# A change to a kernel

A Trainium2 kernel in raw Bass. Each change is traced through the code before it is run; then its result is given, and at the end why.

## The inputs

From the reference program:

~~~python
kernel_name = 'mk_xattn_ffn_d2_seqx_r8_beb0a2'
~~~

The reference program's inputs, by name, type and shape:

~~~text
x: float32 [16, 128, 256]
ctx_512: float32 [16, 128, 64]
L0_ffn_classifier_w: float32 [12, 256]
L0_ffn_e_score_correction_bias: float32 [12]
L0_ffn_gate_w: float32 [8, 128, 256]
L0_ffn_up_w: float32 [8, 128, 256]
L0_ffn_down_w: float32 [8, 256, 128]
L1_xattn_Wq: float32 [2048, 256]
L1_xattn_w_kc_q: float32 [16, 128, 192]
L1_xattn_w_kc_kv: float32 [16, 128, 64]
L1_xattn_W_qr: float32 [16, 192, 64]
L1_xattn_W_kr: float32 [16, 64, 64]
L1_xattn_Wo: float32 [256, 2048]
L1_ffn_w_gate: float32 [1024, 256]
L1_ffn_w_up: float32 [1024, 256]
L1_ffn_w_down: float32 [256, 1024]
~~~

## The kernel

This version passes the check below. Parts that the changes do not touch are left out, as marked.

~~~python
from contextlib import ExitStack
import concourse.bass as bass
import numpy as np
from concourse import mybir
F32 = mybir.dt.float32
F32R = mybir.dt.float32r
BF16 = mybir.dt.bfloat16
U32 = mybir.dt.uint32
ALU = mybir.AluOpType
ACT = mybir.ActivationFunctionType
AX = mybir.AxisListType
B, S, E = 16, 128, 256
CE = 64
EPS = 1e-5
HALVES = E // 128
GROUPS = B // 4
PRODUCTS = ((0, 0), (0, 1), (1, 0))
KV, G, D = 8, 4, 8
# ... lines 19 to 22 left out
VCOLS = KV * (D + 1)
EXPERTS, ZERO, INTER = 8, 4, 128
ROUTES = EXPERTS + ZERO
# ... lines 26 to 31 stand in the diff
CHUNK, MX_STEPS = 3 * 128, SCALE_STEPS + 5
def wait(engine, semaphore, value):
    if isinstance(value, int) and value <= 0:
        return
    engine.wait_ge(semaphore, value)
def inside(n, count):
    return not isinstance(n, int) or 0 <= n < count
def spread(ap, axis, count):
    v = ap.unsqueeze(axis)
    shape = list(v.shape)
    shape[axis] = count
    return v.to_broadcast(shape)
def run_of(ap, j, count=4):
    return ap.rearrange("p (j b) s -> p j b s", b=count)[:, j, :, :]
def load_stage(nc, m, d):
    with ExitStack() as scope:
        sem = lambda name: scope.enter_context(nc.semaphore(name))
# ... lines 49 to 54 left out
        def _(sp):
            for i in range(4):
                sp.dma_start(m.x[:, 4 * i:4 * i + 4, :], d["x"][:, 4 * i:4 * i + 4, :]).then_inc(x_loaded[i], 16)
            sp.dma_start(m.wraw[:, 0:2048].rearrange("p (k n) -> p k n", k=HALVES), d["gate"]).then_inc(m.experts_loaded, 16)
            sp.dma_start(m.wraw[:, 2048:4096].rearrange("p (k n) -> p k n", k=HALVES), d["up"]).then_inc(m.experts_loaded, 16)
# ... lines 60 to 77 left out
        def _(dve):
# ... lines 79 to 83 left out
            for i in range(4):
                dve.wait_ge(kt_hi, i + 1)
                rows = slice(KV4 * D, 2 * KV4 * D)
# ... lines 87 to 103 left out
def grouped_attention(nc, m):
    scale = float(D) ** -0.5
    with ExitStack() as scope:
        sb = lambda name, shape, dt=F32: scope.enter_context(nc.sbuf_tensor(name, shape, dt))
        sem = lambda name: scope.enter_context(nc.semaphore(name))
# ... lines 109 to 113 left out
        negmax = [sb(f"negmax{i}", [S, G, KV]) for i in range(2)]
        pt = [sb(f"pt{i}", [S, G * S]) for i in range(2)]
# ... lines 116 to 118 left out
        bank = lambda k: m.bank(k)
# ... lines 120 to 127 left out
        scored, max_made, max_turned = sem("scored"), sem("max_made"), sem("max_turned")
        max_kept = [sem(f"max_kept{i}") for i in range(2)]
        scored_t, exp_made, weighted = sem("scored_t"), sem("exp_made"), sem("weighted")
        out_kept, out_turned, normed, rec_made, x_made, parts_made, stats_made, var_made = (
            sem(n) for n in ("out_kept", "out_turned", "normed", "rec_made", "x_made", "parts_made1", "stats_made1", "var_made1"))
        block = scope.enter_context(nc.Block())
        def steps(engine, body, last=lambda: None):
            body(-1, 1)
            body(0, 0)
            body(1, 1)
            with engine.Fori(1, B // 2 - 1) as i:
                body(2 * i, 0)
                body(2 * i + 1, 1)
            body(B - 2, 0)
            body(B - 1, 1)
            last()
            body(B, 0)
            body(B + 1, 1)
# ... lines 146 to 293 left out
        def _(pool):
# ... lines 295 to 323 left out
            pool.tensor_copy(m.routes[:, 0, :, :], m.routes_raw[:, :, :]).then_inc(routes_hi, 1)
# ... lines 325 to 334 left out
def turn_rows(nc, m, routes=False):
    with ExitStack() as scope:
        sb = lambda name, shape, dt=F32: scope.enter_context(nc.sbuf_tensor(name, shape, dt))
        sem = lambda name: scope.enter_context(nc.semaphore(name))
        tag = "e" if routes else "l"
        y = [sb(f"y_rows_{tag}{i}", [S, 2, E]) for i in range(2)]
        y_ps = [m.ps[:, i, :].rearrange("p (k b s) -> p k b s", k=HALVES, b=2) for i in range(2)]
        logit_ps = m.ps[:, 2, :]
        pair = lambda part, n: m.yt[:, part, :, :, :].rearrange("p k (n b) s -> p n k b s", b=2)[:, n, :, :, :]
        y_made, y_turned, y_hi, y_lo = (sem(f"t{tag}_{n}") for n in ("y_made", "y_turned", "y_hi", "y_lo"))
        logits_made, logits_kept = sem(f"t{tag}_logits_made"), sem(f"t{tag}_logits_kept")
        block = scope.enter_context(nc.Block())
        def steps(engine, body):
            body(0)
            with engine.Fori(1, GROUPS) as j:
                body(j)
            body(GROUPS)
        @block.tensor
        def _(pe):
            def body(j):
# ... lines 355 to 363 left out
                if routes and inside(j - 1, GROUPS):
                    pe.wait_ge(y_lo, 2 * j)
                    wait(pe, logits_kept, j - 1)
# ... lines 367 to 371 left out
                    t.then_inc(logits_made, 1)
# ... lines 373 to 406 left out
        self.total, self.best = sb("r_total", [S, B]), sb("r_best", [S, B])
        self.e, self.biased, self.number, self.first, self.second = (
            sb(f"r_{name}", [S, B, ROUTES]) for name in ("e", "biased", "number", "first", "second"))
def choose_routes(dve, m, r, then):
    big = 1e30
# ... lines 412 to 429 left out
def routed_experts(nc, m, d):
    with ExitStack() as scope:
        sb = lambda name, shape, dt=F32: scope.enter_context(nc.sbuf_tensor(name, shape, dt))
        sem = lambda name: scope.enter_context(nc.semaphore(name))
        N = 4 * S
        UNITS = GROUPS * EXPERTS
        LO = 32
        WROWS = LO + EXPERTS
        r = RouteTables(sb)
        factor, offset = sb("r_factor", [S, B]), sb("r_offset", [S, B])
        weights = sb("r_weights", [S, B, WROWS])
# ... lines 441 to 450 left out
        scale, inverse = sb("mx_scale", [128, CHUNK // MX]), sb("mx_inverse", [128, CHUNK // MX])
# ... lines 452 to 456 left out
        logits_turned, route, centred, exp_made = sem("logits_turned"), sem("route"), sem("centred"), sem("route_exp")
# ... lines 458 to 461 left out
        weight_spread, h_made, h_hi, h_lo, down_made = (sem(n) for n in ("e_weight", "e_h", "e_h_hi", "e_h_lo", "e_down"))
        x_made, parts_made, stats_made, var_made = (sem(n) for n in ("e_x", "e_parts", "e_stats", "e_var"))
# ... lines 464 to 466 left out
            sem(f"mx_{n}") for n in ("step", "divided", "made", "turned", "kept"))
        block = scope.enter_context(nc.Block())
        def steps(engine, step, routes=lambda: None):
            def group(j):
                for x in range(EXPERTS):
                    step(EXPERTS * j + x, j, x)
                    if isinstance(j, int) and x == 0:
                        routes()
            group(0)
            with engine.Fori(1, GROUPS) as j:
                group(j)
            for x in range(3):
                step(UNITS + x, GROUPS, x)
# ... lines 480 to 487 left out
            def load(c2, j, buf):
                wait(sp, mx_made, 2 * c2 - 2)
                sp.dma_start(raw[buf][:, :, :], d["mx"][c2, :, :, :]).then_inc(mx_loaded[buf], 16)
# ... lines 491 to 555 left out
            def step(u, j, x):
                par, old = x % 2, 1 - x % 2
                if inside(u, UNITS):
                    act.wait_ge(gate_made, u + 1)
                    wait(act, gated_made, u - 1)
                    act.activation(tanh[par][:, :], gate_ps[par], ACT.Tanh, scale=0.5).then_inc(tanh_made, 1)
                if inside(u - 1, UNITS):
                    act.wait_ge(h_made, u)
                    wait(act, down_made, u - 2)
                    act.activation(ht[old][:, 0, :], h[old][:, :], ACT.Copy).then_inc(h_hi, 1)
                if x % 2 == 0 and inside(u - 2, UNITS):
                    c = 4 * j + x // 2
                    act.wait_ge(mx_turned, c)
                    act.activation(m.wq[:, :, :].rearrange("p i (c n) -> p c i n", n=128)[:, c - 1, :, :],
                                   mx_ps.rearrange("p (i n) -> p i n", i=3), ACT.Copy).then_inc(mx_kept, 1)
# ... lines 571 to 574 left out
        def _(dve):
# ... lines 576 to 627 left out
            def quantise(u, j, x):
                c, w = 4 * j + x // 2, raw[(x // 4) % 2][:, (x // 2) % 2, :]
                then = lambda k, instruction: mx_then(instruction, c, k, SCALE_STEPS)
                big = 1.5 * 2.0 ** 22
# ... lines 632 to 652 left out
        def _(pool):
# ... lines 654 to 666 left out
            def step(u, j, x):
                old = 1 - x % 2
                if inside(u, UNITS) and 0 < x < ROTARY_STEPS:
                    pool.wait_ge(rotated, ROTARY_STEPS * j + x)
                if inside(u - 1, UNITS):
                    pool.wait_ge(h_hi, u)
                    pool.tensor_tensor(ht[old][:, 1, :], h[old][:, :], ht[old][:, 0, :].bitcast(F32),
                                       ALU.subtract).then_inc(h_lo, 1)
                if inside(u, UNITS):
                    c, chunk = 4 * j + x // 2, raw[(x // 4) % 2][:, (x // 2) % 2, :].rearrange("p (n c) -> p n c", c=MX)
                    if x % 2 == 0:
                        pool.wait_ge(mx_step, MX_STEPS * c + SCALE_STEPS)
                        pool.tensor_tensor(chunk, chunk, spread(inverse[:, :], 2, MX), ALU.mult).then_inc(mx_divided, 1)
                    else:
                        pool.wait_ge(mx_step, MX_STEPS * (c + 1))
                        wait(pool, mx_turned, c - 1)
                        pool.tensor_tensor(quantised[(x // 2) % 2][:, :].rearrange("p (n c) -> p n c", c=MX), chunk,
                                           spread(scale[:, :], 2, MX), ALU.mult).then_inc(mx_made, 1)
                if inside(u, UNITS) and x < ROTARY_STEPS:
                    rotate_context(pool, m, rotated, j, x)
# ... lines 687 to 689 left out
def rotate_context(pool, m, rotated, j, k):
    half = CE // 2
    kvr, kvs, c, kh, kl = (run_of(v[:, :, :], j) for v in (m.kvr, m.kvs, m.c, m.kh, m.kl))
    t, u = run_of(m.ctx_t[:, 0, :, :], j), run_of(m.ctx_t[:, 1, :, :], j)
    if k == 0:
# ... lines 695 to 697 left out
        step = pool.tensor_tensor(kvs[:, :, half:], c[:, :, 0:half], spread(m.kv_sin[:, half:], 1, 4), ALU.mult)
    elif k == 1:
        step = pool.tensor_tensor(kvr, kvr, kvs, ALU.add)
    elif k == 2:
        step = pool.tensor_tensor(t, t, spread(m.kvt_cos[:, :], 1, 4), ALU.mult)
    elif k == 3:
        step = pool.tensor_tensor(u, u, spread(m.kvt_sin[:, :], 1, 4), ALU.mult)
    elif k == 4:
        step = pool.tensor_tensor(t, t, u, ALU.add)
# ... lines 707 to 935 stand in the diff
    then(4, dve.reciprocal(inverse, scale))
def carry(dve, m):
    dve.memset(m.pause[:, :], 0.0)
def feed_forward(nc, m, out):
    UNIT = 2.0 ** -6
    F8 = mybir.dt.float8e4
    with ExitStack() as scope:
        sb = lambda name, shape, dt=F32: scope.enter_context(nc.sbuf_tensor(name, shape, dt))
        sem = lambda name: scope.enter_context(nc.semaphore(name))
        PAIRS = HEADS // 2
# ... lines 946 to 971 left out
            sem(f"f_{n}") for n in ("y_made", "y_step", "y8_made", "yc_made", "yq_made", "yq_turned", "yq_kept"))
        gate_made, up_made, tanh_made, gated_made, h_made = (
            [sem(f"f_{n}{i}") for i in range(2)] for n in ("gate_made", "up_made", "tanh_made", "gated_made", "h_made"))
        h_step, h8_made, hc_made, hq_made, hq_turned, hq_kept = (
            sem(n) for n in ("f_h_step", "f_h8_made", "f_hc_made", "f_hq_made", "f_hq_turned", "f_hq_kept"))
        down_made, x_made, stored = sem("f_down_made"), sem("f_x_made"), sem("f_stored")
        block = scope.enter_context(nc.Block())
        def project_steps(engine, body):
            body(0)
            with engine.Fori(1, GROUPS) as j:
                body(j)
            body(GROUPS)
        def steps(engine, body):
            for n in range(6):
                body(n, n % 2)
            with engine.Fori(3, B // 2) as i:
                body(2 * i, 0)
                body(2 * i + 1, 1)
            for n in range(B, B + 5):
                body(n, n % 2)
        @block.sync
        def _(sp):
            def store(n):
                sp.wait_ge(x_made, n + 1)
                sp.dma_start(out[:, n, :], m.x[:, n, :]).then_inc(stored, 16)
            with sp.Fori(0, B) as n:
                store(n)
            sp.wait_ge(stored, 16 * B)
        @block.tensor
        def _(pe):
            def project(j):
                if inside(j, GROUPS):
                    for s in range(4):
# ... lines 1005 to 1075 left out
        def _(dve):
            def project(j):
                if not inside(j, GROUPS):
                    return
                for i in range(2):
                    dve.wait_ge(projected, 4 * j + 2 * i + 2)
                    pair = m.x[:, :, :].rearrange("p (n b) e -> p n b e", b=2)[:, 2 * j + i, :, :]
# ... lines 1083 to 1157 left out
        def _(pool):
            def pause():
                pool.tensor_tensor(m.pool_pause[:, :], m.minus_half[:, 0:1], m.minus_half[:, 0:1], ALU.add)
            def project(j):
                for s in range(4):
                    if s == (2 if inside(j, GROUPS) else 0) and inside(j - 1, GROUPS):
                        deviations(j - 1)
                    if inside(j, GROUPS):
                        n = 4 * j + s
                        pool.wait_ge(cs_hi, n + 1)
                        pool.tensor_tensor(cs[s % 2][:, 1, :, :],
                                           m.ctxt[:, :, :].rearrange("p k (b s) -> p b k s", s=S)[:, n, :, :],
                                           cs[s % 2][:, 0, :, :].bitcast(F32), ALU.subtract).then_inc(cs_lo, 1)
            def deviations(j):
                pool.wait_ge(stats_made, 4 * j + 4)
                wait(pool, y_made, 4 * j)
                pool.tensor_tensor(var[:, :], mv[:, :, 1], m.eps[:, 0:1].to_broadcast([S, 4]), ALU.add).then_inc(var_made, 1)
                pool.wait_ge(var_made, 2 * j + 1)
                pool.tensor_tensor(rstd[:, :, 0], var[:, :], m.minus_half[:, 0:4], ALU.pow).then_inc(var_made, 1)
            def body(n, par):
                old = 1 - par
                if inside(n - 1, B):
                    pool.wait_ge(hc_made, n)
                    wait(pool, hq_turned, n - 2)
                    pool.tensor_tensor(blocks(hq[old][:, :]), blocks(hc[old][:, :]), spread(hscale[old][:, :], 2, MX),
                                       ALU.mult).then_inc(hq_made, 1)
                if inside(n, B):
# ... lines 1185 to 1187 left out
                    pool.tensor_tensor(blocks(h8[par][:, :]), blocks(h[par][:, :]), spread(hinverse[par][:, :], 2, MX),
                                       ALU.mult, saturate=False).then_inc(h8_made, 1)
            project_steps(pool, project)
            steps(pool, body)
class Memory:
# ... lines 1193 to 1199 stand in the diff
        self.mv = sb("mv", [S, B, 2])
        self.var = sb("var", [S, B])
        self.rstd = sb("rstd", [S, B, 1])
        self.minus_half = sb("minus_half", [S, B])
        self.route_bias = sb("route_bias", [S, ROUTES])
        self.route_number = sb("route_number", [S, ROUTES])
        self.routes_raw = sb("routes_raw", [128, HALVES, ROUTES])
        self.routes = sb("routes", [128, 2, HALVES, ROUTES], F32R)
# ... lines 1208 to 1215 stand in the diff
        self.wq = sb("wq", [128, 3, 2048], BF16)
        self.ps = scope.enter_context(nc.psum_tensor("ps", [128, 6, 512], F32))
        self.ps16 = scope.enter_context(nc.psum_tensor("ps16", [128, 2, 1024], BF16))
    def bank(self, k):
        return self.ps[:, k, :] if k < 6 else self.ps16[:, k - 6, :].bitcast(F32)
def program(nc, d, out):
# ... lines 1222 to 1227 stand in the diff
                m.wraw = sb("wraw", [128, 6144])
                m.ktraw = sb("ktraw", [AROWS, B, 2, S])
# ... lines 1230 to 1233 left out
            m.yt = experts.enter_context(nc.sbuf_tensor("yt_experts", [128, 2, HALVES, B, S], F32R))
            turn_rows(nc, m, routes=True)
            with ExitStack() as context:
                m.ctx_t = context.enter_context(nc.sbuf_tensor("ctx_t", [2 * CE, 2, B, S], F32))
                m.kvs = context.enter_context(nc.sbuf_tensor("kvs", [S, B, CE], F32))
                routed_experts(nc, m, d)
        m.wc = scope.enter_context(nc.sbuf_tensor("wc", [128, 2, HEADS // 2, E], F32R))
        m.ctxt = scope.enter_context(nc.sbuf_tensor("ctxt", [128, HEADS // 2, B * S], F32))
        with ExitStack() as latent:
            m.yt = latent.enter_context(nc.sbuf_tensor("yt_all", [128, 2, HALVES, B, S], F32R))
# ... lines 1244 to 1246 left out
def rotary(dim):
    inverse = np.float32(1.0) / np.float32(10000.0) ** (np.arange(0, dim, 2, dtype=np.float32) / np.float32(dim))
    angle = np.arange(S, dtype=np.float32)[:, None] * inverse[None, :].astype(np.float32)
    return (np.repeat(f(angle.astype(np.float64)).astype(np.float32), 2, axis=1) for f in (np.sin, np.cos))
def shape_constants():
# ... lines 1252 to 1254 left out
            diag[(part * KV4 + k) * D:(part * KV4 + k + 1) * D, :, k] = 1.0
    for half in range(2):
# ... lines 1257 to 1263 stand in the diff
            "kvt_cos": np.concatenate([kv_cos.T, kv_cos.T]), "kvt_sin": np.concatenate([kv_sin.T, kv_sin.T]),
            "ident": np.eye(128, dtype=np.float32), "diag": diag.reshape(AROWS, KV),
            "route_number": np.broadcast_to(np.arange(ROUTES, dtype=np.float32), (S, ROUTES))}
def grouped(a, axis):
# ... lines 1268 to 1272 left out
def laid_out(inputs):
# ... lines 1274 to 1276 left out
    rows = ctx.reshape(B, S, 2, KV4 * D).transpose(3, 0, 2, 1)
    d["ctx_rows"] = np.concatenate([rows, rows, rows, np.ones((KV, B, 2, S), np.float32)])
    for name in ("gate", "up"):
        w = grouped(arrays[f"L0_ffn_{name}_w"], 2)
        d[name] = w.reshape(EXPERTS * INTER, HALVES, 128).transpose(2, 1, 0)
    d["down"] = grouped(arrays["L0_ffn_down_w"], 1).transpose(2, 0, 1)
    d["routes"] = grouped(arrays["L0_ffn_classifier_w"], 1).reshape(ROUTES, HALVES, 128).transpose(2, 1, 0)
    d["route_bias"] = np.broadcast_to(arrays["L0_ffn_e_score_correction_bias"], (S, ROUTES))
# ... lines 1285 to 1293 stand in the diff
    tiles = []
    for name in ("gate", "up", "down"):
# ... lines 1296 to 1314 left out
~~~

## The check

Each version is built for the chip and then run in the instruction-level simulator with its race detector on. The run must end, and the outputs must be finite and agree with the reference within bounds. A version can fail by a data race, a semaphore race, a deadlock, NaN or inf, wrong values, a read of memory that it has not written, or a refusal by the build. The simulator fills memory that was never written with NaN and refuses most reads of bytes that still belong to an earlier tile.

## Change 1, to the kernel above

~~~diff
--- before.py
+++ after.py
@@ -26,6 +26,7 @@
 TOP_SCALE = 1.5
 ROUTE_STEPS, ROTARY_STEPS = 21, 7
 HEADS, CQ, CQH, KDIM = 16, 192, 96, 128
+THIRD = 128 - CQH
 FFN, MX = 1024, 32
 EXPONENT = 0x7F800000
 SCALE_STEPS = 4
@@ -342,7 +343,8 @@
         logit_ps = m.ps[:, 2, :]
         pair = lambda part, n: m.yt[:, part, :, :, :].rearrange("p k (n b) s -> p n k b s", b=2)[:, n, :, :, :]
         y_made, y_turned, y_hi, y_lo = (sem(f"t{tag}_{n}") for n in ("y_made", "y_turned", "y_hi", "y_lo"))
-        logits_made, logits_kept = sem(f"t{tag}_logits_made"), sem(f"t{tag}_logits_kept")
+        if routes:
+            logits_made, logits_kept = sem("logits_made"), sem("logits_kept")
         block = scope.enter_context(nc.Block())
         def steps(engine, body):
             body(0)
@@ -707,229 +709,265 @@
     elif k == 5:
         step = pool.tensor_copy(kh, t)
     elif k == 6:
-        step = pool.tensor_tensor(kl, run_of(m.ctx_t[0:CE, 0, :, :], j), run_of(m.kh[0:CE, :, :], j).bitcast(F32),
-                                  ALU.subtract)
+        step = pool.tensor_tensor(kl, t, kh.bitcast(F32), ALU.subtract)
     step.then_inc(rotated, 1)
 def latent_attention(nc, m, d):
     with ExitStack() as scope:
         sb = lambda name, shape, dt=F32: scope.enter_context(nc.sbuf_tensor(name, shape, dt))
         sem = lambda name: scope.enter_context(nc.semaphore(name))
-        STEPS = HEADS * GROUPS
+        two = lambda name: [sem(f"l_{name}{h}") for h in "AB"]
+        PAIRS, TILES = HEADS // 2, 3
+        STEPS = PAIRS * GROUPS
         N = 4 * S
-        wide = [sb(f"wide{i}", [KDIM, E + CQ + CE + E]) for i in range(2)]
-        narrow = [sb(f"narrow{i}", [CE, CQ + 2 * CE]) for i in range(2)]
-        a = [sb(f"a{i}", [128, 2, HALVES, CQ], F32R) for i in range(2)]
-        b = [sb(f"b{i}", [CQH, 2, 2 * CE]) for i in range(2)]
-        turned = [sb(f"turned{i}", [CQH, 4, N]) for i in range(2)]
-        q = [t[:, 0:2, :] for t in turned]
-        qs = [sb(f"qs{i}", [2 * CE, N], F32R) for i in range(2)]
-        negmax = [sb(f"l_negmax{i}", [S, 4]) for i in range(2)]
-        total = [sb(f"l_total{i}", [S, 4]) for i in range(2)]
-        inverse = [sb(f"l_inverse{i}", [S, 4]) for i in range(2)]
-        p = [sb(f"p{i}", [S, 4, S]) for i in range(2)]
-        pt = [sb(f"l_pt{i}", [S, N]) for i in range(2)]
-        bank = lambda k: m.bank(k)
-        big_ps, q_ps, s_ps = [bank(0)[0:CQH, :], bank(1)[0:CQH, :]], bank(2), [bank(3), bank(4)]
-        pt_ps, ctx_ps, a_ps, bc_ps = bank(5), bank(6), bank(7), bank(7)
-        loaded = [sem(f"l_loaded{i}") for i in range(2)]
-        a_made, b_made, c_made = sem("l_a_made"), sem("l_b_made"), sem("l_c_made")
-        a_hi, a_lo, b_kept, c_hi, c_lo = (sem(n) for n in ("l_a_hi", "l_a_lo", "l_b_kept", "l_c_hi", "l_c_lo"))
-        big = [sem("l_big0"), sem("l_big1")]
-        turned0, turned1 = sem("l_turned0"), sem("l_turned1")
-        q_made, narrowed, q_hi, q_lo = (sem(n) for n in ("l_q_made", "l_narrowed", "l_q_hi", "l_q_lo"))
-        scored, max_made, exp_made, inverted, normed = (
-            sem(n) for n in ("l_scored", "l_max_made", "l_exp_made", "l_inverted", "l_normed"))
-        p_turned, p_kept, ctx_made, ctx_kept = (sem(n) for n in ("l_p_turned", "l_p_kept", "l_ctx_made", "l_ctx_kept"))
+        wide = sb("wide", [KDIM, 2, E + CQ + CE + E])
+        narrow = sb("narrow", [2 * CE, TILES * 128 + 2 * CE])
+        a = [sb(f"a{i}", [128, 2, HALVES, TILES * 128], F32R) for i in range(2)]
+        b = [sb(f"b{i}", [128, TILES, 2 * CE]) for i in range(2)]
+        turned = sb("turned", [128, 2 * TILES, N])
+        q = sb("q", [128, TILES, N])
+        qs = sb("qs", [2 * CE, 2, N], F32R)
+        negmax, total, inverse = (sb(f"l_{n}", [S, 2, 4]) for n in ("negmax", "total", "inverse"))
+        p, pt = sb("p", [S, 2, 4, S]), sb("l_pt", [S, 2, N])
+        tile_ps, q_ps, s_ps = [m.bank(t) for t in range(TILES)], m.bank(3), [m.bank(4), m.bank(5)]
+        pt_ps, ctx_ps, w_ps = [m.bank(6), m.bank(7)], m.bank(6), m.bank(7)
+        hi_rows, lo_rows = [slice(0, CE), slice(CE, 2 * CE)], [slice(CE, 2 * CE), slice(0, CE)]
+        loaded = sem("l_loaded")
+        a_made, a_hi, a_lo, b_made, b_kept, c_made, c_hi, c_lo = (
+            sem(f"l_{n}") for n in ("a_made", "a_hi", "a_lo", "b_made", "b_kept", "c_made", "c_hi", "c_lo"))
+        tile_made, tile_turned = [sem(f"l_tile{t}") for t in range(TILES)], [sem(f"l_turned{t}") for t in range(TILES)]
+        q01_made, q2_made, narrowed = sem("l_q01_made"), sem("l_q2_made"), sem("l_narrowed")
+        q_hi, q_lo, scored, max_made, exp_made, inverted, normed, p_turned, p_kept = (
+            two(n) for n in ("q_hi", "q_lo", "scored", "max_made", "exp_made", "inverted", "normed", "p_turned", "p_kept"))
+        ctx_made, ctx_kept = sem("l_ctx_made"), sem("l_ctx_kept")
         block = scope.enter_context(nc.Block())
-        def steps(engine, step, prepare):
-            def pair(i, last=False):
-                for k in range(2 * GROUPS):
-                    step(2 * GROUPS * i + k, i, k)
-                    if k == 1:
-                        prepare(2 * i + 1, i, 1)
-                    if k == 5 and not last:
-                        prepare(2 * i + 2, i + 1, 0)
-            prepare(0, 0, 0)
-            pair(0)
-            with engine.Fori(1, HEADS // 2 - 1) as i:
-                pair(i)
-            pair(HEADS // 2 - 1, last=True)
-            for k in range(4):
-                step(STEPS + k, None, k)
+        def steps(engine, step, prepare=lambda piece, i, par: None):
+            def pair(i, par, last=False):
+                for j in range(GROUPS):
+                    def extra(position):
+                        if not last and j in (1, 2):
+                            prepare(2 * (j - 1) + position, i + 1, 1 - par)
+                    step(4 * i + j, i, j, par, extra)
+            for piece in range(4):
+                prepare(piece, 0, 0)
+            pair(0, 0)
+            pair(1, 1)
+            with engine.Fori(1, PAIRS // 2 - 1) as k:
+                pair(2 * k, 0)
+                pair(2 * k + 1, 1)
+            pair(PAIRS - 2, 0)
+            pair(PAIRS - 1, 1, last=True)
+            for j in range(2):
+                step(STEPS + j, PAIRS, j, 0, lambda position: None)
         @block.sync
         def _(sp):
-            def load(h, par):
-                wait(sp, c_made, h - 1)
-                sp.dma_start(wide[par][:, :], d["wide"][h, :, :]).then_inc(loaded[par], 16)
-                sp.dma_start(narrow[par][:, :], d["narrow"][h, :, :]).then_inc(loaded[par], 16)
-            load(0, 0)
-            load(1, 1)
-            with sp.Fori(1, HEADS // 2) as i:
-                load(2 * i, 0)
-                load(2 * i + 1, 1)
+            def load(i):
+                wait(sp, b_made, i)
+                wait(sp, c_made, i)
+                sp.dma_start(wide[:, :, :], d["wide"][i, :, :, :]).then_inc(loaded, 16)
+                sp.dma_start(narrow[:, :], d["narrow"][i, :, :]).then_inc(loaded, 16)
+            load(0)
+            with sp.Fori(1, PAIRS) as i:
+                load(i)
         @block.tensor
         def _(pe):
-            def prepare(h, i, par):
-                pe.wait_ge(loaded[par], 32 * i + 32)
-                wait(pe, c_lo, h)
-                w = wide[par]
-                for k in range(HALVES):
-                    t = pe.matmul(a_ps[:, k * CQ:(k + 1) * CQ], w[:, k * 128:(k + 1) * 128], w[:, E:E + CQ],
-                                  start=True, stop=True)
-                t.then_inc(a_made, 1)
-                pe.wait_ge(a_lo, h + 1)
-                for k in range(2):
-                    t = pe.matmul(bc_ps[0:CQH, k * 2 * CE:(k + 1) * 2 * CE], narrow[par][:, k * CQH:(k + 1) * CQH],
-                                  narrow[par][:, CQ:], start=True, stop=True)
-                t.then_inc(b_made, 1)
-                pe.matmul(bc_ps[par * CE:(par + 1) * CE, 256:512], w[:, E + CQ:E + CQ + CE], w[:, E + CQ + CE:],
-                          start=True, stop=True).then_inc(c_made, 1)
-            def step(n, i, k):
-                par = k % 2
+            def prepare(piece, i, par):
+                first = isinstance(i, int) and i == 0
+                if piece < 2:
+                    if piece == 0:
+                        pe.wait_ge(loaded, 32 * i + 32)
+                        wait(pe, b_kept, i)
+                        if not first:
+                            wait(pe, p_kept[1], 4 * (i - 1))
+                    else:
+                        pe.wait_ge(a_lo, 2 * i + 1)
+                    for head in range(2):
+                        wq = wide[:, head, piece * 128:(piece + 1) * 128]
+                        both = w_ps[:, 0:256].rearrange("p (t c) -> p t c", t=2)
+                        cut = slice(0, CQH) if head == 0 else slice(CQH, 128)
+                        width = 2 * CQH if head == 0 else 2 * (128 - CQH)
+                        t = pe.matmul(both[:, :, cut], wq,
+                                      wide[:, head, E:E + width].rearrange("p (t c) -> p t c", t=2), start=True, stop=True)
+                    t = pe.matmul(w_ps[:, 256:384], wq, wide[:, 1, E + width:E + CQ], start=True, stop=True)
+                    t.then_inc(a_made, 1)
+                elif piece == 2:
+                    pe.wait_ge(a_lo, 2 * i + 2)
+                    if not first:
+                        wait(pe, p_kept[1], 4 * (i - 1) + 1)
+                    for head in range(2):
+                        t = pe.matmul(w_ps[head * CE:(head + 1) * CE, 0:E], wide[:, head, E + CQ:E + CQ + CE],
+                                      wide[:, head, E + CQ + CE:], start=True, stop=True)
+                    t.then_inc(c_made, 1)
+                else:
+                    pe.wait_ge(c_lo, i + 1)
+                    for k in range(TILES):
+                        t = pe.matmul(w_ps[:, k * 2 * CE:(k + 1) * 2 * CE], narrow[:, k * 128:(k + 1) * 128],
+                                      narrow[:, TILES * 128:], start=True, stop=True)
+                    t.then_inc(b_made, 1)
+            def tile(n, j, par, k):
+                wait(pe, tile_turned[k], n)
+                for kin in range(HALVES):
+                    for t3, (pa, py) in enumerate(PRODUCTS):
+                        t = pe.matmul(tile_ps[k], a[par][:, pa, kin, k * 128:(k + 1) * 128],
+                                      m.yt[:, py, kin, 4 * j:4 * j + 4, :].rearrange("p b s -> p (b s)"),
+                                      start=(kin == 0 and t3 == 0), stop=(kin == 1 and t3 == 2))
+                t.then_inc(tile_made[k], 1)
+            def step(n, i, j, par, extra):
                 if inside(n, STEPS):
-                    head, j = k // GROUPS, k % GROUPS
                     if j == 0:
-                        pe.wait_ge(a_lo, 2 * i + head + 1)
-                    wait(pe, turned1, n)
-                    for half in range(2):
-                        for kin in range(HALVES):
-                            for t3, (pa, py) in enumerate(((0, 0), (0, 1), (1, 0))):
-                                t = pe.matmul(big_ps[half], a[head][:, pa, kin, half * CQH:(half + 1) * CQH],
-                                              m.yt[:, py, kin, 4 * j:4 * j + 4, :].rearrange("p b s -> p (b s)"),
-                                              start=(kin == 0 and t3 == 0), stop=(kin == 1 and t3 == 2))
-                        t.then_inc(big[half], 1)
+                        pe.wait_ge(a_lo, 2 * i + 2)
+                    tile(n, j, par, 0)
+                    tile(n, j, par, 1)
                 if inside(n - 1, STEPS):
-                    old = 1 - par
-                    head = ((k - 1) % 8) // GROUPS
-                    pe.wait_ge(q_made, n)
-                    if (k - 1) % GROUPS == 0:
-                        pe.wait_ge(b_kept, (n - 1 - (k - 1) % GROUPS) // GROUPS + 1 if isinstance(n, int)
-                                   else 2 * i + head + 1)
-                    wait(pe, q_lo, n - 1)
-                    for half in range(2):
-                        t = pe.matmul(q_ps, b[head][:, half, :], q[old][:, half, :],
-                                      start=(half == 0), stop=(half == 1))
+                    weights = par if j >= 1 else 1 - par
+                    pe.wait_ge(q01_made, n)
+                    if j == 1:
+                        pe.wait_ge(b_kept, i + 1)
+                    pe.wait_ge(q2_made, n)
+                    wait(pe, q_lo[1], n - 1)
+                    for k in range(TILES):
+                        t = pe.matmul(q_ps, b[weights][:, k, :], q[:, k, :], start=(k == 0), stop=(k == TILES - 1))
                     t.then_inc(narrowed, 1)
-                if inside(n - 4, STEPS):
-                    head, j = ((k - 4) % 8) // GROUPS, (k - 4) % GROUPS
-                    pe.wait_ge(p_kept, n - 3)
-                    wait(pe, ctx_kept, n - 4)
-                    for s in range(4):
-                        t = pe.matmul(ctx_ps[head * CE:(head + 1) * CE, s * S:(s + 1) * S], m.kvr[:, 4 * j + s, :],
-                                      pt[par][:, s * S:(s + 1) * S], start=True, stop=True)
+                if inside(n - 2, STEPS):
+                    for head in range(2):
+                        pe.wait_ge(normed[head], n - 1)
+                        if head == 0:
+                            wait(pe, ctx_kept, n - 2)
+                        elif j == 2 and inside(i + 1, PAIRS):
+                            pe.wait_ge(a_lo, 2 * i + 4)
+                        elif j == 3 and inside(i + 1, PAIRS):
+                            pe.wait_ge(b_kept, i + 2)
+                        for s in range(4):
+                            t = pe.transpose(pt_ps[head][:, s * S:(s + 1) * S], p[:, head, s, :], m.ident[:, :])
+                        t.then_inc(p_turned[head], 1)
+                if inside(n, STEPS):
+                    tile(n, j, par, 2)
+                if inside(n - 2, STEPS):
+                    for head in range(2):
+                        pe.wait_ge(p_kept[head], n - 1)
+                        for s in range(4):
+                            t = pe.matmul(ctx_ps[head * CE:(head + 1) * CE, s * S:(s + 1) * S],
+                                          m.kvr[:, 4 * ((j - 2) % GROUPS) + s, :], pt[:, head, s * S:(s + 1) * S],
+                                          start=True, stop=True)
                     t.then_inc(ctx_made, 1)
-                if inside(n - 2, STEPS):
-                    j = (k - 2) % GROUPS
-                    pe.wait_ge(q_lo, n - 1)
-                    wait(pe, exp_made, n - 3)
-                    for s in range(4):
-                        out = s_ps[par][:, s * S:(s + 1) * S]
-                        pe.matmul(out, qs[par][:, s * S:(s + 1) * S], m.kh[:, 4 * j + s, :], start=True, stop=False)
-                        t = pe.matmul(out, qs[par][0:CE, s * S:(s + 1) * S], m.kl[:, 4 * j + s, :],
-                                      start=False, stop=True)
-                    t.then_inc(scored, 1)
-                if inside(n - 3, STEPS):
-                    old = 1 - par
-                    pe.wait_ge(normed, n - 2)
-                    wait(pe, p_kept, n - 3)
-                    for s in range(4):
-                        t = pe.transpose(pt_ps[:, s * S:(s + 1) * S], p[old][:, s, :], m.ident[:, :])
-                    t.then_inc(p_turned, 1)
+                extra(0)
+                if inside(n - 1, STEPS):
+                    for head in range(2):
+                        pe.wait_ge(q_lo[head], n)
+                        wait(pe, exp_made[head], n - 1)
+                        for s in range(4):
+                            out, seq = s_ps[head][:, s * S:(s + 1) * S], 4 * ((j - 1) % GROUPS) + s
+                            pe.matmul(out, qs[:, head, s * S:(s + 1) * S], m.kh[:, seq, :], start=True, stop=False)
+                            t = pe.matmul(out, qs[hi_rows[head], head, s * S:(s + 1) * S], m.kl[hi_rows[head], seq, :],
+                                          start=False, stop=True)
+                        t.then_inc(scored[head], 1)
+                extra(1)
             steps(pe, step, prepare)
         @block.scalar
         def _(act):
-            def prepare(h, i, par):
-                act.wait_ge(a_made, h + 1)
-                act.activation(a[par][:, 0, :, :].rearrange("p k c -> p (k c)"), a_ps[:, 0:HALVES * CQ],
-                               ACT.Copy).then_inc(a_hi, 1)
-                act.wait_ge(b_made, h + 1)
-                act.wait_ge(c_made, h + 1)
-                act.activation(b[par][:, :, :].rearrange("p k c -> p (k c)"), bc_ps[0:CQH, 0:4 * CE],
-                               ACT.Copy).then_inc(b_kept, 1)
-                act.activation(m.wc[par * CE:(par + 1) * CE, 0, i, :], bc_ps[par * CE:(par + 1) * CE, 256:512],
-                               ACT.Copy).then_inc(c_hi, 1)
-            def step(n, i, k):
-                par, old = k % 2, 1 - k % 2
-                if inside(n - 3, STEPS):
-                    act.wait_ge(max_made, n - 2)
-                    wait(act, p_turned, n - 4)
-                    for s in range(4):
-                        t = act.activation(p[old][:, s, :], s_ps[old][:, s * S:(s + 1) * S], ACT.Exp,
-                                           bias=negmax[old][:, s:s + 1], accum_out=total[old][:, s:s + 1])
-                    t.then_inc(exp_made, 1)
+            def prepare(piece, i, par):
+                if piece < 2:
+                    act.wait_ge(a_made, 2 * i + piece + 1)
+                    act.activation(a[par][:, 0, piece, :], w_ps[:, 0:TILES * 128], ACT.Copy).then_inc(a_hi, 1)
+                elif piece == 2:
+                    act.wait_ge(c_made, i + 1)
+                    act.activation(m.wc[:, 0, i, :], w_ps[:, 0:E], ACT.Copy).then_inc(c_hi, 1)
+                else:
+                    act.wait_ge(b_made, i + 1)
+                    act.activation(b[par][:, :, :].rearrange("p k c -> p (k c)"), w_ps[:, 0:TILES * 128],
+                                   ACT.Copy).then_inc(b_kept, 1)
+            def step(n, i, j, par, extra):
+                if inside(n - 2, STEPS):
+                    for head in range(2):
+                        act.wait_ge(max_made[head], n - 1)
+                        wait(act, p_turned[head], n - 2)
+                        wait(act, inverted[head], n - 2)
+                        for s in range(4):
+                            t = act.activation(p[:, head, s, :], s_ps[head][:, s * S:(s + 1) * S], ACT.Exp,
+                                               bias=negmax[:, head, s:s + 1], accum_out=total[:, head, s:s + 1])
+                        t.then_inc(exp_made[head], 1)
                 if inside(n - 1, STEPS):
                     act.wait_ge(narrowed, n)
-                    wait(act, scored, n - 2)
-                    act.activation(qs[old][:, :], q_ps, ACT.Copy).then_inc(q_hi, 1)
-                if inside(n - 4, STEPS):
-                    head, j = ((k - 4) % 8) // GROUPS, (k - 4) % GROUPS
-                    if isinstance(n, int):
-                        which = (n - 4) // (2 * GROUPS)
-                    else:
-                        which = i if k >= 4 else i - 1
-                    act.wait_ge(ctx_made, n - 3)
-                    act.activation(m.ctxt[head * CE:(head + 1) * CE, which, j * N:(j + 1) * N],
-                                   ctx_ps[head * CE:(head + 1) * CE, :], ACT.Copy).then_inc(ctx_kept, 1)
-                if inside(n - 3, STEPS):
-                    act.wait_ge(p_turned, n - 2)
-                    wait(act, ctx_made, n - 4)
-                    act.activation(pt[old][:, :], pt_ps, ACT.Copy).then_inc(p_kept, 1)
+                    for head in range(2):
+                        wait(act, scored[head], n - 1)
+                        act.activation(qs[hi_rows[head], head, :], q_ps[hi_rows[head], :], ACT.Copy).then_inc(q_hi[head], 1)
+                if inside(n - 2, STEPS):
+                    for head in range(2):
+                        act.wait_ge(p_turned[head], n - 1)
+                        wait(act, ctx_made, n - 2)
+                        act.activation(pt[:, head, :], pt_ps[head], ACT.Copy).then_inc(p_kept[head], 1)
+                    act.wait_ge(ctx_made, n - 1)
+                    act.activation(m.ctxt[:, i if j >= 2 else i - 1, (j - 2) % GROUPS * N:((j - 2) % GROUPS + 1) * N],
+                                   ctx_ps, ACT.Copy).then_inc(ctx_kept, 1)
+                extra(0)
+                extra(1)
             steps(act, step, prepare)
         @block.vector
         def _(dve):
-            def prepare(h, i, par):
-                dve.wait_ge(a_hi, h + 1)
-                dve.tensor_tensor(a[par][:, 1, :, :].rearrange("p k c -> p (k c)"), a_ps[:, 0:HALVES * CQ],
-                                  a[par][:, 0, :, :].bitcast(F32).rearrange("p k c -> p (k c)"),
-                                  ALU.subtract).then_inc(a_lo, 1)
-                dve.wait_ge(b_kept, h + 1)
-                dve.wait_ge(c_hi, h + 1)
-                rows = slice(par * CE, (par + 1) * CE)
-                dve.tensor_tensor(m.wc[rows, 1, i, :], bc_ps[rows, 256:512], m.wc[rows, 0, i, :].bitcast(F32),
-                                  ALU.subtract).then_inc(c_lo, 1)
-            def rotate(out, bank, table):
-                return dve.tensor_tensor(out.rearrange("p (b s) -> p b s", b=4),
-                                         bank.rearrange("p (b s) -> p b s", b=4), spread(table, 1, 4), ALU.mult)
-            def step(n, i, k):
-                par, old = k % 2, 1 - k % 2
+            def prepare(piece, i, par):
+                if piece < 2:
+                    dve.wait_ge(a_hi, 2 * i + piece + 1)
+                    dve.tensor_tensor(a[par][:, 1, piece, :], w_ps[:, 0:TILES * 128],
+                                      a[par][:, 0, piece, :].bitcast(F32), ALU.subtract).then_inc(a_lo, 1)
+                elif piece == 2:
+                    dve.wait_ge(c_hi, i + 1)
+                    dve.tensor_tensor(m.wc[:, 1, i, :], w_ps[:, 0:E], m.wc[:, 0, i, :].bitcast(F32),
+                                      ALU.subtract).then_inc(c_lo, 1)
+            def rotate(k, tile, table, out_rows=slice(0, 128), rows=slice(0, 128)):
+                return dve.tensor_tensor(turned[out_rows, k, :].rearrange("p (b s) -> p b s", b=4),
+                                         tile_ps[tile][rows, :].rearrange("p (b s) -> p b s", b=4),
+                                         spread(m.rope[rows, table, :], 1, 4), ALU.mult)
+            def step(n, i, j, par, extra):
+                if inside(n - 2, STEPS):
+                    for head in range(2):
+                        dve.wait_ge(scored[head], n - 1)
+                        wait(dve, exp_made[head], n - 2)
+                        dve.tensor_reduce(negmax[:, head, :], s_ps[head].rearrange("s (b l) -> s b l", b=4),
+                                          AX.X, ALU.max, negate=True).then_inc(max_made[head], 1)
+                for k in range(2):
+                    if inside(n, STEPS):
+                        dve.wait_ge(tile_made[k], n + 1)
+                        wait(dve, q01_made, n)
+                        rotate(2 * k, k, 2 * k)
+                        rotate(2 * k + 1, k, 2 * k + 1).then_inc(tile_turned[k], 1)
+                    if inside(n - 2, STEPS):
+                        dve.wait_ge(exp_made[k], n - 1)
+                        wait(dve, normed[k], n - 2)
+                        dve.reciprocal(inverse[:, k, :], total[:, k, :]).then_inc(inverted[k], 1)
+                if inside(n - 1, STEPS):
+                    for head in range(2):
+                        dve.wait_ge(q_hi[head], n)
+                        if head == 0:
+                            dve.wait_ge(q_hi[1], n)
+                        dve.tensor_tensor(qs[lo_rows[head], head, :], q_ps[hi_rows[head], :],
+                                          qs[hi_rows[head], head, :].bitcast(F32), ALU.subtract).then_inc(q_lo[head], 1)
                 if inside(n, STEPS):
-                    dve.wait_ge(big[0], n + 1)
-                    wait(dve, narrowed, n - 1)
-                    rotate(turned[par][:, 0, :], big_ps[0], m.rope[:, 0, :])
-                    rotate(turned[par][:, 1, :], big_ps[0], m.rope[:, 1, :]).then_inc(turned0, 1)
-                if inside(n - 3, STEPS):
-                    dve.wait_ge(exp_made, n - 2)
-                    wait(dve, normed, n - 4)
-                    dve.reciprocal(inverse[old][:, :], total[old][:, :]).then_inc(inverted, 1)
-                if inside(n, STEPS):
-                    dve.wait_ge(big[1], n + 1)
-                    rotate(turned[par][:, 2, :], big_ps[1], m.rope[:, 2, :])
-                    rotate(turned[par][:, 3, :], big_ps[1], m.rope[:, 3, :]).then_inc(turned1, 1)
-                if inside(n - 1, STEPS):
-                    dve.wait_ge(q_hi, n)
-                    dve.tensor_tensor(qs[old][CE:, :], q_ps[CE:, :], qs[old][CE:, :].bitcast(F32),
-                                      ALU.subtract).then_inc(q_lo, 1)
-                if inside(n - 2, STEPS):
-                    dve.wait_ge(scored, n - 1)
-                    wait(dve, exp_made, n - 3)
-                    dve.tensor_reduce(negmax[par][:, :], s_ps[par].rearrange("s (b l) -> s b l", b=4),
-                                      AX.X, ALU.max, negate=True).then_inc(max_made, 1)
+                    dve.wait_ge(tile_made[2], n + 1)
+                    wait(dve, q2_made, n)
+                    rotate(4, 2, 4)
+                    rotate(5, 2, 5, slice(CE, 2 * CE), slice(0, CE))
+                    rotate(5, 2, 5, slice(0, CE), slice(CE, 2 * CE)).then_inc(tile_turned[2], 1)
+                extra(0)
+                extra(1)
             steps(dve, step, prepare)
         @block.gpsimd
         def _(pool):
-            def step(n, i, k):
-                par, old = k % 2, 1 - k % 2
-                if inside(n - 3, STEPS):
-                    pool.wait_ge(inverted, n - 2)
-                    pool.tensor_tensor(p[old][:, :, :], p[old][:, :, :], spread(inverse[old][:, :], 2, S),
-                                       ALU.mult).then_inc(normed, 1)
+            def step(n, i, j, par, extra):
+                if inside(n - 1, STEPS):
+                    pool.wait_ge(tile_turned[2], n)
+                    wait(pool, narrowed, n - 1)
+                    pool.tensor_tensor(q[:, 2, :], turned[:, 4, :], turned[:, 5, :], ALU.add).then_inc(q2_made, 1)
+                if inside(n - 2, STEPS):
+                    for head in range(2):
+                        pool.wait_ge(inverted[head], n - 1)
+                        pool.tensor_tensor(p[:, head, :, :], p[:, head, :, :], spread(inverse[:, head, :], 2, S),
+                                           ALU.mult).then_inc(normed[head], 1)
                 if inside(n, STEPS):
-                    pool.wait_ge(turned1, n + 1)
-                    pool.wait_ge(turned0, n + 1)
-                    pool.tensor_tensor(q[par][:, 0, :], turned[par][:, 0, :], turned[par][:, 2, :], ALU.add)
-                    pool.tensor_tensor(q[par][:, 1, :], turned[par][:, 1, :], turned[par][:, 3, :],
-                                       ALU.add).then_inc(q_made, 1)
-            steps(pool, step, lambda h, i, par: None)
+                    pool.wait_ge(tile_turned[1], n + 1)
+                    pool.wait_ge(tile_turned[0], n + 1)
+                    wait(pool, narrowed, n)
+                    pool.tensor_tensor(q[:, 0, :], turned[:, 0, :], turned[:, 2, :], ALU.add)
+                    pool.tensor_tensor(q[:, 1, :], turned[:, 1, :], turned[:, 3, :], ALU.add).then_inc(q01_made, 1)
+            steps(pool, step)
 def block_scale(dve, then, scale, inverse, unit):
     then(2, dve.tensor_scalar(scale.bitcast(U32), scale.bitcast(U32), EXPONENT, None, ALU.bitwise_and))
     then(3, dve.tensor_scalar(scale, scale, 0.25 / unit, 2.0 ** -122 / unit, ALU.mult, ALU.max))
@@ -974,7 +1012,7 @@
             [sem(f"f_{n}{i}") for i in range(2)] for n in ("gate_made", "up_made", "tanh_made", "gated_made", "h_made"))
         h_step, h8_made, hc_made, hq_made, hq_turned, hq_kept = (
             sem(n) for n in ("f_h_step", "f_h8_made", "f_hc_made", "f_hq_made", "f_hq_turned", "f_hq_kept"))
-        down_made, x_made, stored = sem("f_down_made"), sem("f_x_made"), sem("f_stored")
+        down_made, x_made = sem("f_down_made"), sem("f_x_made")
         block = scope.enter_context(nc.Block())
         def project_steps(engine, body):
             body(0)
@@ -993,10 +1031,10 @@
         def _(sp):
             def store(n):
                 sp.wait_ge(x_made, n + 1)
-                sp.dma_start(out[:, n, :], m.x[:, n, :]).then_inc(stored, 16)
+                sp.dma_start(out[:, n, :], m.x[:, n, :]).then_inc(m.stored, 16)
             with sp.Fori(0, B) as n:
                 store(n)
-            sp.wait_ge(stored, 16 * B)
+            sp.wait_ge(m.stored, 16 * B)
         @block.tensor
         def _(pe):
             def project(j):
@@ -1193,7 +1231,6 @@
     def __init__(self, nc, scope):
         sb = lambda name, shape, dt=F32: scope.enter_context(nc.sbuf_tensor(name, shape, dt))
         self.x = sb("x", [S, B, E])
-        self.c = sb("c", [S, B, CE])
         self.ident = sb("ident", [128, 128])
         self.diag = sb("diag", [AROWS, KV])
         self.parts = sb("parts", [S, B, 6])
@@ -1208,8 +1245,9 @@
         self.experts_loaded = scope.enter_context(nc.semaphore("experts_loaded"))
         self.kv_cos, self.kv_sin = sb("kv_cos", [S, CE]), sb("kv_sin", [S, CE])
         self.kvt_cos, self.kvt_sin = sb("kvt_cos", [2 * CE, S]), sb("kvt_sin", [2 * CE, S])
-        self.rope, self.kvr = sb("rope", [CQH, 4, S]), sb("kvr", [S, B, CE])
-        self.kh, self.kl = sb("kh", [2 * CE, B, S], F32R), sb("kl", [CE, B, S], F32R)
+        self.rope, self.kvr = sb("rope", [128, 6, S]), sb("kvr", [S, B, CE])
+        self.kh, self.kl = sb("kh", [2 * CE, B, S], F32R), sb("kl", [2 * CE, B, S], F32R)
+        self.stored = scope.enter_context(nc.semaphore("stored"))
         self.rope_loaded = scope.enter_context(nc.semaphore("rope_loaded"))
         self.pause, self.pool_pause, self.eps = sb("pause", [S, 1]), sb("pool_pause", [S, 1]), sb("eps", [S, 1])
         self.ident16 = sb("ident16", [128, 128], BF16)
@@ -1222,6 +1260,7 @@
     with ExitStack() as scope:
         m = Memory(nc, scope)
         with ExitStack() as experts:
+            m.c = experts.enter_context(nc.sbuf_tensor("c", [S, B, CE], F32))
             m.wsplit = experts.enter_context(nc.sbuf_tensor("wsplit", [128, 2, 6144], F32R))
             with ExitStack() as first:
                 sb = lambda name, shape, dt=F32: first.enter_context(nc.sbuf_tensor(name, shape, dt))
@@ -1257,7 +1296,11 @@
         for k in range(KV4):
             diag[QROWS + half * KV4 + k, half, k] = 1.0
     sin, cos = rotary(CQ)
-    rope = np.stack([cos[:, :CQH], sin[:, CQH:], -sin[:, :CQH], cos[:, CQH:]]).transpose(2, 0, 1)
+    sin, cos = sin.T, cos.T
+    third, rest = slice(0, THIRD), slice(THIRD, CQH)
+    first_tiles = [np.concatenate([v, v[third]]) for v in (cos[:CQH], sin[CQH:], -sin[:CQH], cos[CQH:])]
+    last_tile = [np.concatenate([cos[:CQH][rest], cos[CQH:][rest]]), np.concatenate([sin[CQH:][rest], -sin[:CQH][rest]])]
+    rope = np.stack(first_tiles + last_tile, axis=1)
     kv_sin, kv_cos = rotary(CE)
     kv_sin = np.concatenate([-kv_sin[:, :CE // 2], kv_sin[:, CE // 2:]], axis=1)
     return {"kv_cos": kv_cos, "kv_sin": kv_sin, "rope": rope,
@@ -1285,9 +1328,20 @@
     heads = lambda name: arrays[f"L1_xattn_{name}"]
     wq = grouped(heads("Wq"), 1).reshape(HEADS, KDIM, E)
     wo = grouped(heads("Wo"), 0).reshape(E, HEADS, KDIM).transpose(1, 2, 0)
-    d["wide"] = np.concatenate([wq, heads("w_kc_q"), heads("w_kc_kv"), wo], axis=2)
+    wkq, wqr = heads("w_kc_q").copy(), heads("W_qr").transpose(0, 2, 1).copy()
+    order = np.concatenate([np.arange(THIRD), CQH + np.arange(THIRD),
+                            np.arange(THIRD, CQH), CQH + np.arange(THIRD, CQH)])
+    wkq[1::2], wqr[1::2] = wkq[1::2][:, :, order], wqr[1::2][:, :, order]
+    wide = np.concatenate([wq, wkq, heads("w_kc_kv"), wo], axis=2)
+    d["wide"] = wide.reshape(HEADS // 2, 2, KDIM, -1).transpose(0, 2, 1, 3)
+    narrow = np.zeros((HEADS // 2, 2, CE, 4 * 128), np.float32)
+    for half in range(2):
+        narrow[:, 0, :, half * 128:half * 128 + CQH] = wqr[0::2][:, :, half * CQH:(half + 1) * CQH]
+        narrow[:, 1, :, half * 128 + CQH:half * 128 + 128] = wqr[1::2][:, :, half * THIRD:(half + 1) * THIRD]
+    narrow[:, 1, :, 256:384] = wqr[1::2][:, :, 2 * THIRD:]
     wkr = heads("W_kr").transpose(0, 2, 1)
-    d["narrow"] = np.concatenate([heads("W_qr").transpose(0, 2, 1), wkr, wkr], axis=2)
+    narrow[:, 0, :, 384:384 + CE], narrow[:, 1, :, 384 + CE:] = wkr[0::2], wkr[1::2]
+    d["narrow"] = narrow.reshape(HEADS // 2, 2 * CE, 4 * 128)
     t = ctx.transpose(2, 0, 1)
     swapped = np.concatenate([t[CE // 2:], t[:CE // 2]])
     d["ctx_t"] = np.stack([np.concatenate([t, t]), np.concatenate([swapped, swapped])], axis=1)
~~~

### Trace

1. The diff, in order.
- `THIRD = 128 - CQH` = 32, used by the latent packing.
- `turn_rows`: the `logits_*` semaphores exist only if `routes`.
- `rotate_context` k == 6: `kl` becomes 128 rows, from `t` and `kh`.
- `latent_attention`: rewritten to two heads per step, three 128-row query tiles, banks 0-2 tiles, 3 `q_ps`, 4-5 `s_ps`, 6 `pt_ps[0]` and `ctx_ps`, 7 `pt_ps[1]` and `w_ps`.
- `stored` moves to Memory; `c` moves to the experts scope; `rope` is [128, 6, S], `kl` 128 rows.
- Host: `rope`, `wide` and `narrow` repacked.

2. `turn_rows`. The visible uses, `if routes and inside(j - 1, GROUPS)`, look the names up only when routes is true. The other bodies are left out.

3. `m.c` is now made before the `first` scope. Its visible reader, `rotate_context` under `routed_experts`, is still inside `experts`. `m.stored` replaces `stored` at all three uses, total 16 * 16 = 256. Both close.

4. Is the new `kl` ordered on Pool? Step 6 needs `kh` from step 5: `pool.wait_ge(rotated, ROTARY_STEPS * j + x)` waits for it. The views are both 128 rows, and all 128 rows of `kl` get written before the latent block.

5. Host layout. Order is x1[0:32], x2[0:32], x1[32:96], x2[32:96], 192 columns. For head A `both[:, :, 0:96]` takes 2 x 96 columns; for B `both[:, :, 96:128]` takes 2 x 32, then `w_ps[:, 256:384]` takes the remaining 128. `narrow` has A in rows 0-63 and B in rows 64-127 with zeros elsewhere, so the K = 128 product is block diagonal: A's output columns 0-63, B's 64-127. Shapes: wide [8, 128, 2, 768], narrow [8, 128, 512], matching the tiles.

6. Rotation. Tiles 0 and 1: q0 = x1 cos1 - x2 sin1, q1 = x1 sin2 + x2 cos2, with B using the first 32 entries of each table. Tile 2: `rotate(4, 2, 4)` multiplies by cos of both halves; `rotate(5, 2, 5, slice(CE, 2 * CE), slice(0, CE))` puts x1 sin2 in rows 64-127 and its partner puts -x2 sin1 in rows 0-63. The sum is the rotation. Each instruction has one PSUM and one SBUF input on the same rows, and the output begins at partition 64 or 0; the Trainium skill's Vector page describes an output start quadrant separately from inputs and only holds the next instruction. Legal as far as it states.

7. Scores. For B the high part is rows 64-127, the low part rows 0-63; `kh` holds the context in both halves, so K = 128 gives hi*kh + lo*kh, and `kl[hi_rows[head]]` adds hi*kl on matching partitions. Correct for both heads.

8. Does bank 7 race between `w_ps` and `pt_ps[1]`? Pair i, j = 1, n = 4i+1: transposes of index 4i-1 end, and piece 0 of pair i+1 waits `p_kept[1]` >= 4i, which is exactly that read. j = 2: head 1 waits `a_lo` >= 2i+4, both pieces consumed; then piece 2 waits `p_kept[1]` >= 4i+1. j = 3: head 1 waits `b_kept` >= i+2, after piece 3. Piece 3 itself waits `c_lo`. First trip, i+1 = 1: the value 0 is skipped and no transpose has run at n = 1. Last: i = 7 has `last=True` and `inside(8, 8)` is false. Every handover has its wait.

9. Bank 6. Transposes of head 0 wait `ctx_kept` >= n-2, the previous context read. The context matmul of head 0 waits `p_kept[0]` >= n-1, so ACT has left the bank. ACT reads `ctx_ps` only after `ctx_made` >= n-1. Closed.

10. Single buffers. `turned[0:4]`: DVE waits `q01_made` >= n. `turned[4:6]`: `q2_made` >= n. `q[:, 0:2]`: Pool waits `narrowed` >= n; `q[:, 2]`: n-1, the previous index. `qs`: ACT waits `scored[head]` >= n-1, and DVE follows `q_hi`. `q_ps`: PE waits `q_lo[1]`, which follows `q_lo[0]` on the strict-FIFO Vector queue. `p`, `total`, `inverse`, `negmax` and `pt` wait `p_turned` n-2, `inverted` n-2, `normed` n-2, `exp_made` n-2 and `ctx_made` n-2. Each names the preceding index.

11. Double buffers. `a[1 - par]` and `b[1 - par]` are refilled at j = 1 and 2, after the last tile (previous j = 3) and last narrowing (this j = 0, `weights = 1 - par`) on PE; `a_made` and `b_made` come from later matmuls, which complete in order. At the tail, n = 32 has par 0, so b[1], pair 7's buffer.

12. Is there a deadlock? Step n of PE: tiles 0-1 need `tile_turned` n from DVE step n-1; narrowing needs Pool's `q2_made` n, from DVE's tail of step n-1; transposes need exp, reciprocal and Pool of index n-2, whose DVE part needs tiles 0-1 already issued; `p_kept` needs ACT past `q_hi`, which needs `narrowed`, already issued; scores need `q_lo` n, which DVE does before tile 2. Extra pieces come last on ACT and DVE, and piece 1 waits only `a_lo` from extra(0). SP reloads after `b_made` and `c_made` i, so piece 0's `loaded` 32i+32 can be met. Trips n = 0, 1, 4i+2 and 33 all unwind.

13. Semaphore race on `loaded`: two DMAs, 32 per load, and the next load starts only after PE consumed the former. Partial counts cannot meet the wait.

14. Space in the latent scope, bytes per partition. New local: 6144 + 2048 + 12288 + 3072 + 12288 + 6144 + 4096 + 96 + 4096 + 4096 = 54368; old 45664. Memory: `c` -4096, `rope` +1024. Net +5632. Outer: `ctxt` 65536, `yt` 32768, `wc` 16384, `x` 16384, `kh`+`kl` 16384, `wq` 12288, `kvr` 4096, `rope` 3072, `ident` 512, other visible items about 2700. Total about 224500. The previous version already stands near 218900, above the about 208 KiB left after a 16 KiB scratch, so a scratch of that size cannot be charged there; against the whole 229376 about 4900 remain, before any smaller scratch. Tight, with a few lines of Memory left out, but within the active size.

15. Experts scope grows only by `rope`, 1024 bytes; its total cannot be formed here.

16. Weighing: no race, wrong index or cycle was found. The riskiest new access is `w_ps` sharing bank 7 with `pt_ps[1]`, closed by `pe.wait_ge(a_lo, 2 * i + 4)`, `pe.wait_ge(b_kept, i + 2)` and the `p_kept[1]` waits. The remaining risk is SBUF space. The forecast is a pass.

Verdict before the run: it passes the check (chance of passing: 80 in 100).

### Result

The version passed the check.

## Why change 1 passed

A near version deadlocked:

~~~text
DeadlockException: Deadlock detected!
simulate(): machine quiescent with 7 timeline(s) still parked — deadlock:
  The program has branches, so an instruction said to be still to come may never run.
  Core 0: PE is stuck at I-5628 (EventSemaphore, just before kernel.py:838): l_a_lo (Sem190) is 16 and must be >= 18. Everything found on this core that adds to it has run; DVE I-7109 (TensorTensor, kernel.py:907) is the last in program order.
  Core 0: DVE is stuck at I-7310 (EventSemaphore, just before kernel.py:922): l_scoredA (Sem209) is 31 and must be >= 32. PE I-5652 (Matmult, kernel.py:858) would add 1, but comes 21 instructions after I-5628, where PE is stuck.
[cut]
~~~

From that version to this one (the hunks that bear on the fault; 4 others are left out):

~~~diff
--- before.py
+++ after.py
@@ -832,7 +833,8 @@
                         if head == 0:
                             wait(pe, ctx_kept, n - 2)
-                        else:
-                            wait(pe, a_lo, 2 * i + (4 if j == 2 and inside(i + 1, PAIRS) else 2))
-                            wait(pe, b_kept, i + (2 if j == 3 and inside(i + 1, PAIRS) else 1) if inside(i, PAIRS) else PAIRS)
+                        elif j == 2 and inside(i + 1, PAIRS):
+                            pe.wait_ge(a_lo, 2 * i + 4)
+                        elif j == 3 and inside(i + 1, PAIRS):
+                            pe.wait_ge(b_kept, i + 2)
                         for s in range(4):
                             t = pe.transpose(pt_ps[head][:, s * S:(s + 1) * S], p[:, head, s, :], m.ident[:, :])
~~~

The easiest place to break is bank 7. `w_ps` holds the next pair's weights there, and `pt_ps[1]` holds the transposes of head 1, so PE must wait for the weights to be read out.

The guards are `pe.wait_ge(a_lo, 2 * i + 4)` at j = 2 and `pe.wait_ge(b_kept, i + 2)` at j = 3. Both stand under `inside(i + 1, PAIRS)`, so they ask only for a pair that exists.

The near version waited in its `else` for every j, the tail included. The tail calls `step(STEPS + j, PAIRS, j, 0, ...)`. At n = 32, i = 8 and j = 0, head 1 asked for `a_lo` >= 2 * 8 + 2 = 18. Eight pairs with two `a_lo` increments each give 16, which is the message's "is 16 and must be >= 18". The scores of index 31 follow on PE, so `l_scoredA` stays at 31 and DVE parks.

In the passing version neither `elif` is taken at j = 0 or 1. Its largest demands are 2 * 6 + 4 = 16 and 6 + 2 = 8, both reached. The rule comes from the code and the message: a wait must not exceed the increments that can run. That PE would hang likewise on a chip is not run.

The trace in hindsight. The forecast was right. Step 8 decided it: both guarded waits and the `p_kept[1]` waits were traced to the last pair. Step 12 took the tail through n = 33, though it did not total `a_lo`.

Step 3 is false in "at all three uses": the diff shows two, one `then_inc` and one `wait_ge`; the total of 256 holds. Step 14 is false in "about 2700": the printed remaining Memory items come to 2924, so the total is 224716 and 4660 bytes remain below 229376. It is also false in "with a few lines of Memory left out": every line of `Memory` stands in the listing or in the diff. Step 6 is false in "only holds the next instruction": on the Vector page a changed output start quadrant holds the instruction that has it, and `hold_next` concerns a pointer scalar. Nothing here turned on that.

The pass settles that the build finds space. The printed tiles alone exceed 212992, so the pass also bears out step 14 that a scratch of the full 16 KiB was not taken out of the 229376. Step 2 rested on left-out bodies.

To carry over. When a software-pipelined loop has tail steps with a pair index past the last, compute each wait's value there and compare it with the total increments its semaphore can ever receive.
